# A change to a kernel

A Trainium2 kernel in raw Bass. Each change is traced through the code before it is run; then its result is given, and at the end why.

## The inputs

From the reference program:

~~~python
kernel_name = 'mk_prb_d1_jaxref_r8_c9dc63'
_drawn_inputs = setup_inputs
def setup_inputs(seed: int=0):
    np.random.seed(seed)
    _w = jnp.asarray
    def _L0_attn_setup():
        import jax, jax.numpy as jnp
        import numpy as np
        HEADS = 16
        SCALE = 8.0
        EPS = 1e-12
        def _l2norm(t):
            n = jnp.sqrt(jnp.sum(t * t, axis=-1, keepdims=True))
            return t / jnp.maximum(n, EPS)
        key = jax.random.key(seed)
        k0, k1, k2, k3, k4 = jax.random.split(key, 5)
        b, n, d = (1, 512, 128)
        w_scale = 1.0 / np.sqrt(d)
        return {'x': jax.random.normal(k0, (b, n, d), dtype=jnp.float32), 'Wq': jax.random.normal(k1, (d, d), dtype=jnp.float32) * w_scale, 'Wk': jax.random.normal(k2, (d, d), dtype=jnp.float32) * w_scale, 'Wv': jax.random.normal(k3, (d, d), dtype=jnp.float32) * w_scale, 'Wo': jax.random.normal(k4, (d, d), dtype=jnp.float32) * w_scale}
    _L0_attn_in = _L0_attn_setup()
    def _L0_ffn_setup():
        import jax, jax.numpy as jnp
        import numpy as np
        B, S, H, M, E, K = (4, 256, 128, 512, 8, 2)
        key = jax.random.key(seed)
        ks = jax.random.split(key, 6)
        x = jax.random.normal(ks[0], (B, S, H), dtype=jnp.float32)
        Wr = jax.random.normal(ks[1], (E, H), dtype=jnp.float32) * (1.0 / np.sqrt(H))
        W1 = jax.random.normal(ks[2], (E, M, H), dtype=jnp.float32) * np.sqrt(2.0 / (H + M))
        b1 = jax.random.normal(ks[3], (E, M), dtype=jnp.float32) * 1e-06
        W2 = jax.random.normal(ks[4], (E, H, M), dtype=jnp.float32) * np.sqrt(2.0 / (H + M))
        b2 = jax.random.normal(ks[5], (E, H), dtype=jnp.float32) * 1e-06
        return {'x': x, 'Wr': Wr, 'W1': W1, 'b1': b1, 'W2': W2, 'b2': b2}
    _L0_ffn_in = _L0_ffn_setup()
    _d = {'L0_attn_x': _L0_attn_in['x'], 'L0_attn_Wq': _L0_attn_in['Wq'], 'L0_attn_Wk': _L0_attn_in['Wk'], 'L0_attn_Wv': _L0_attn_in['Wv'], 'L0_attn_Wo': _L0_attn_in['Wo'], 'L0_ffn_Wr': _L0_ffn_in['Wr'], 'L0_ffn_W1': _L0_ffn_in['W1'], 'L0_ffn_b1': _L0_ffn_in['b1'], 'L0_ffn_W2': _L0_ffn_in['W2'], 'L0_ffn_b2': _L0_ffn_in['b2']}
    _x0 = _d['L0_attn_x']
    _d['L0_attn_x'] = jax.random.normal(jax.random.fold_in(jax.random.key(seed), 1), (16, 512, 128), dtype=_x0.dtype)
    del _x0
    return _d
def setup_inputs(seed=0):
    import zlib
    import numpy as np
    out = dict(_drawn_inputs(seed))
    spreads = {}
    factors = {}
    for name, (base, spread) in spreads.items():
        noise = np.random.default_rng([zlib.crc32(name.encode()), seed]).standard_normal(out[name].shape)
        drawn = base * np.exp(spread * noise) if base else spread * noise
        out[name] = jnp.asarray(drawn.astype(out[name].dtype))
    for name, factor in factors.items():
        out[name] = (out[name] * factor).astype(out[name].dtype)
    return out
~~~

## The kernel

This version passes the check below. Parts that the changes do not touch are left out, as marked.

~~~python
from contextlib import ExitStack
import concourse.bass as bass
from concourse import mybir
P = 128
ALU = mybir.AluOpType
ACT = mybir.ActivationFunctionType
AX = mybir.AxisListType
F32 = mybir.dt.float32
F16 = mybir.dt.float16
I32 = mybir.dt.int32
def build(nc, x, Wq, Wk, Wv, Wo, Wr, W1, b1, W2_, b2, out):
    NB, N, D = x.shape
    E, M, _ = W1.shape
    H, DH = 16, D // 16
    TB = N // P
    T = NB * TB
    QH, NQ = 4, H // 4
    MC = M // P
    TOPK = 2
# ... lines 20 to 24 left out
    HALF = NB // 2
    EARLY = (TOPK * HALF * N - E * (FT - 1) + FT - 1) // FT
    COVER = (TOPK * HALF * N + E * (FT - 1)) // FT
    BACK0 = COVER + 7
    MOVES = TB * TOPK
    SCALE, NORM_EPS, LN_EPS = 8.0, 1e-12, 1e-5
    UP = 64.0
    NQK = 2 * H
    WV0, WEND = E + 2 * D, E + 3 * D
    B1C, W2C, B2C = M, M + MC, 2 * M + MC
    WX = B2C + D
# ... lines 36 to 41 left out
    VW = 2 * DH + 2
    with ExitStack() as ctx:
# ... lines 44 to 53 left out
        xn_rows = dram("xn_rows", [NB, N, D])
        xn_cols = dram("xn_cols", [NB, D, N])
        slot_x = dram("slot_x", [SLOTS + E * FT, D])
        slot_y = dram("slot_y", [SLOTS, D])
        identf = sb("identf", [P, P])
        identh = sb("identh", [P, P], F16)
        before = sb("before", [P, P], F16)
        ones = sb("ones", [P, P], F16)
        causal = sb("causal", [P, P])
        zeros = sb("zeros", [P, D])
# ... lines 64 to 67 left out
        wo = sb("wo", [P, D])
        wexp = sb("wexp", [P, E, WX])
        b1n = sb("b1n", [E * MC, P])
        acc = sb("acc", [P, T, D])
        xs = sb("xs", [P, 2, 2, TB, D])
# ... lines 73 to 76 left out
        xns = sb("xns", [P, 2, TB, D])
# ... lines 78 to 85 left out
        sq = flat_prob[:, 2 * M:2 * M + 2 * TB * 2 * D].rearrange("p (s t c) -> p s t c", s=2, t=TB)
# ... lines 87 to 113 left out
        qn = sb("qn", [P, NQK, DH])
        dup = sb("dup", [P, TB, 2, H, 4 * DH], F16)
        qks = sb("qks", [P, 2, 2, NQ, N], F16)
        v = sb("v", [P, 2, TB * H, VW])
# ... lines 118 to 124 left out
        rows = sb("rows", [P, 2, TOPK, TB, D])
# ... lines 126 to 137 left out
        assert 2 * MC * FT + 2 * WX <= UN * UW and D == P and NB * TB * E == 512
        psum = ctx.enter_context(nc.psum_tensor("psum", [P, 8, 512], F32))
# ... lines 140 to 142 left out
        ps_pick = psum[:, 6, 3 * D:3 * D + FFN_TILES]
# ... lines 144 to 153 left out
        cleared, counts_read, ranks_read = sems("cleared counts_read ranks_read")
        residue_ready, later_ready = sems("residue_ready later_ready")
        gap_exp, = sems("gap_exp")
        pick_ready, picked, plan_ready = sems("pick_ready picked plan_ready")
        xt_in, proj_done, rn_done, qn_done, proj_evac = sems("xt_in proj_done rn_done qn_done proj_evac")
# ... lines 159 to 161 left out
        pv_done, o_evac, otr_done = sems("pv_done o_evac otr_done")
        rs_done, norm_done, ontr_done, ot_ready = sems("rs_done norm_done ontr_done ot_ready")
        outp_done, added, idx_ready, combined, stored = sems("outp_done added idx_ready combined stored")
# ... lines 165 to 168 left out
        def some(count):
            return not isinstance(count, int) or count > 0
        def counted_by(eng, count):
            return count if isinstance(count, int) else eng.to_reg(count)
        def known(i, value):
            return isinstance(i, int) and i == value
# ... lines 175 to 190 left out
        def attention(eng, body, between):
            for b in range(3):
                body(b, b % 2)
            with eng.Fori(1, HALF // 2 - 1) as i:
                body(2 * i + 1, 1)
                body(2 * i + 2, 0)
            body(HALF - 1, 1)
            between()
            body(HALF, 0, second=True)
            with eng.Fori(HALF // 2, NB // 2 - 2) as i:
                body(2 * i + 1, 1, second=True)
                body(2 * i + 2, 0, second=True)
            body(NB - 3, 1, second=True)
            body(NB - 2, 0, second=True)
            body(NB - 1, 1, second=True, last=True)
# ... lines 206 to 214 left out
        def _(sp):
# ... lines 216 to 242 left out
            sp.dma_start(wall[:, E:E + D], Wq).then_inc(w_in, 16)
            sp.dma_start(wall[:, E + D:WV0], Wk).then_inc(w_in, 16)
# ... lines 245 to 256 left out
            b2_all = b2.rearrange("e d -> (e d)").rearrange("(a e d) -> a e d", a=1, e=E).broadcast_to([P, E, D])
# ... lines 258 to 260 left out
            nothing = zeros[:].rearrange("p (a d) -> p a d", a=1).broadcast_to([P, SLOTS // P - TOPK * T, D])
            sp.dma_start(spare, nothing).then_inc(zeroed, 16)
            def load_rows(m, j):
                if some(8 * MOVES * (m - j)):
                    sp.wait_ge(moved[j], 8 * MOVES * (m - j))
                sp.dma_start(rows[:, j, 0], batch_rows(xn_rows, m)).then_inc(rows_in[j], 16)
            def turn_qk(b, t, par):
                tiles, units = counted_by(sp, TB * b + t + 1), counted_by(sp, UN * NQ * (b - 1))
# ... lines 269 to 287 left out
            for e in range(E):
                k = sp.value_load(last_i[0:1, e:e + 1], min_val=0, max_val=FFN_TILES + E - 1)
                nothing = zeros[:].rearrange("p (a d) -> p a d", a=1).broadcast_to([P, FJ, D])
# ... lines 291 to 295 left out
            def store_out(m):
                sp.wait_ge(added, m + 1)
                sp.dma_start(batch_rows(out, m), acc[:, at(TB * m, TB), :]).then_inc(stored, 16)
            def body(b, par, second=False, last=False):
                if not last:
# ... lines 301 to 304 left out
                if not (last or known(b, HALF - 1)):
                    if not known(b, NB - 2):
                        load_xt(b + 2)
                if not second:
                    if not (known(b, 0) or known(b, 1)):
                        load_rows(b + 1, 1 - par)
                else:
                    if not known(b, HALF):
                        count = counted_by(sp, MOVES * (b - 1))
                        sp.wait_ge(made, 1)
                        sp.wait_ge(combined, count)
                        store_out(b - HALF - 1)
# ... lines 317 to 324 left out
            def between():
                for j in range(2):
                    sp.wait_ge(moved[j], 8 * MOVES * HALF)
                for k in range(3):
                    load_tile(k, k % 2)
                load_rows(HALF + 1, 1)
                def step(k, s):
                    if isinstance(k, int) and k + 3 == EARLY:
                        for j in range(2):
                            sp.wait_ge(moved[j], 8 * MOVES * NB)
# ... lines 335 to 338 left out
                    if known(k, 3):
                        load_xt(HALF + 1)
                    if isinstance(k, int) and k < 4:
                        load_acc(T // 2 + T // 8 * k, T // 8)
                    if isinstance(k, int) and k % 3 == 1 and HALF + 1 + k // 3 < NB and k > 3:
                        load_rows(HALF + 1 + k // 3, (HALF + 1 + k // 3) % 2)
# ... lines 345 to 353 left out
            sp.wait_ge(combined, MOVES * NB)
# ... lines 355 to 358 left out
        def _(pool):
# ... lines 360 to 383 left out
            pool.memset(v[:, :, :, DH:DH + 1], 1.0)
# ... lines 385 to 391 left out
            def sum_squares(i):
                for s in range(2):
                    b = 2 * i + s
                    src = sq[:, s].rearrange("p t (h d) -> p t h d", d=DH)
# ... lines 396 to 415 left out
            def move(m, j, o, back, early=False):
                if o == 0:
                    before_it = 8 * MOVES * ((NB + m if back else m) - j)
                    if some(before_it):
                        pool.wait_ge(moved[j], before_it)
# ... lines 421 to 424 left out
                    if back:
                        count = counted_by(pool, MOVES * (m - 1))
# ... lines 427 to 454 left out
            def body(b, par, second=False, last=False):
                if known(b, HALF):
                    for s in range(2):
                        pool.wait_ge(y_out[s], 16 * ((FFN_TILES + 1 - s) // 2))
                for w in range(NQ):
                    n = NQ * b + w
                    for half in range(2):
# ... lines 462 to 473 left out
                        if known(b, 1) or known(b, 2):
                            first = 3 * MOVES // 2 * (b - 1) + 3 * slot // 2
                            order = [(k // MOVES, k // MOVES % 2, k % MOVES)
                                     for k in range(first, first + 3 * (slot + 1) // 2 - 3 * slot // 2)]
                        if known(b, HALF - 1):
                            order = [(b, par, 2 * slot), (b, par, 2 * slot + 1)] if slot < MOVES // 2 else \
                                [(HALF, 0, slot - MOVES // 2)]
                        if last:
                            order = [(b, par, o) for o in range(2 * slot, 2 * slot + 2)] if slot < MOVES // 2 else []
                        for m, j, o in order:
                            move(m, j, o, second)
            def between():
                for j in range(2):
                    for o in range(MOVES // 2 if j == 0 else 0, MOVES):
                        move(HALF + j, j, o, False)
                with pool.Fori(HALF // 2 + 1, NB // 2) as i:
                    for j in range(2):
                        for o in range(MOVES):
# ... lines 492 to 494 left out
                for j in range(2):
                    for o in range(MOVES):
                        move(j, j, o, True, early=True)
                with pool.Fori(1, HALF // 2) as i:
                    for j in range(2):
                        for o in range(MOVES):
# ... lines 501 to 503 left out
        def _(act):
# ... lines 505 to 527 left out
                        act.wait_ge(joint_done, TB * (2 * i + s - 3))
                    act.copy(xts[:, par, s], psum[:, s, :]).then_inc(xts_ready, 1)
                if not known(i, 0):
                    squares(i - 1, 0)
                if not known(i, NB // 2 - 1):
                    deviation(i + 1)
                if not known(i, 0):
                    squares(i - 1, 1)
                if not (known(i, 0) or known(i, 1)):
                    roots(i - 2)
                for k in range(2):
                    act.wait_ge(wtr_done, 2 * i + k + 1)
                    w = wexp[:, at(i), k * W2C:k * W2C + M]
                    act.copy(w, psum[:, 6 + k, :].rearrange("p (a m) -> p a m", a=1)).then_inc(wt_ready, 1)
            deviation(0)
            stage_a(act, step)
            for s in range(2):
                squares(NB // 2 - 1, s)
            roots(NB // 2 - 2)
            roots(NB // 2 - 1)
            def copy_o(k):
                act.wait_ge(pv_done, 2 * k + 2)
                if some(k):
                    act.wait_ge(otr_done, k)
                act.copy(osb, ps_o).then_inc(o_evac, 1)
            def body(b, par, second=False, last=False):
                for q in range(NQ):
                    n = NQ * b + q
                    for u in range(UN):
                        act.wait_ge(scored, UN * n + u + 1)
                        if u == 0:
                            if some(n - 1):
# ... lines 560 to 566 stand in the diff
                    if c % 2 == 0:
                        act.wait_ge(hid_done, 2 * k + c // 2 + 1)
                    if c == 0:
                        if some(k - 1):
                            act.wait_ge(y_done, k - 1)
                    act.activation(hs[:, s, c, :], psum[:, 2 * s + c // 2, (c % 2) * FT:(c % 2 + 1) * FT],
                                   ACT.Gelu, bias=ws[:, s, B1C + c:B1C + c + 1]).then_inc(gelu_done, 1)
            def between():
                copy_o(2 * HALF - 1)
                act.wait_ge(selected, T // ST)
                act.activation(gapx[:, 0, :], gap[:], ACT.Exp).then_inc(gap_exp, 1)
                expert_tiles(act, gelus)
            attention(act, body, between)
            copy_o(2 * NB - 1)
        @block.tensor
        def _(pe):
            pe.wait_ge(made, 2)
            def joint(i, par):
                for s in range(2):
                    pe.wait_ge(xts_ready, 2 * i + s + 1)
                    for t in range(TB):
                        tile = TB * (2 * i + s) + t
                        if some(tile - TB + 1):
                            pe.wait_ge(sq_ready, tile - TB + 1)
                        pe.matmul(psum[:, 2 + t, 0:WV0], xts[:, par, s, t * P:(t + 1) * P], wall[:, 0:WV0],
                                  start=True, stop=True).then_inc(joint_done, 1)
            def step(i, par, j):
                for s in range(2):
                    pe.wait_ge(xn_ready, 2 * i + s + 1)
                    if some(2 * i + s - 1):
                        pe.wait_ge(xts_ready, 2 * i + s - 1)
                    for t in range(TB):
# ... lines 599 to 614 left out
            def project(b, t):
                tile = TB * b + t
                if t == 0:
                    pe.wait_ge(xt_in, 16 * (b + 1))
                    if some(b - 2):
                        pe.wait_ge(added, b - 2)
                if not known(b, 0):
                    pe.wait_ge(proj_evac, tile - 1)
                bank = psum[:, t, :] if known(b, 0) else psum[:, 5 + t % 2, :]
                pe.matmul(bank[:, 0:3 * D], xt[:, t * P:(t + 1) * P], wall[:, E:WEND],
                          start=True, stop=True).then_inc(proj_done, 1)
            pairs = [v[:, i].rearrange("p (m j) x -> p m (j x)", j=2) for i in range(2)]
            def scores(b, par, w, u):
                n = NQ * b + w
                if w == 0 and u == 0:
                    for t in range(TB):
                        pe.wait_ge(qk_turned[t], 16 * (b + 1))
                if some(UN * n + u - 1):
                    pe.wait_ge(exp_done, UN * n + u - 1)
                s = score[(w + u) % 2]
                q = 2 * (w // 2) + u // 2
                if u == 4:
                    parts = [(2 * (w // 2) + ch, 2, ch * 2 * P, 2 * P, 2 * P) for ch in range(2)]
                elif u % 2 == 0:
                    parts = [(q, 0, 0, 0, N)]
                else:
                    parts = [(q, 1, P, P, N - P), (q, 3, 0, 3 * P, P)]
                for q, kt, col, first, cols in parts:
                    for r in range(2):
                        g = 64 * r + 32 * (w % 2)
                        mm = pe.matmul(s[:, r * N + col:r * N + col + cols], qks[g:g + 32, par, 1, q, kt * P:(kt + 1) * P],
                                       qks[g:g + 32, par, 0, q, first:first + cols], start=True, stop=True)
                mm.then_inc(scored, 1)
            def weigh(b, par, w, parts):
                n, odd = NQ * b + w, w % 2
                for i in parts:
                    kt, slot, col, first, cols = PARTS[i]
                    if i == 0:
                        if not odd and some(2 * b + w // 2):
                            pe.wait_ge(o_evac, 2 * b + w // 2)
                        pe.wait_ge(exp_done, UN * n + 3)
                    if i == 1:
                        pe.wait_ge(masked, 3 * n + 2)
                    if i == 2:
                        pe.wait_ge(masked, 3 * n + 3)
                    if i == 4:
                        pe.wait_ge(masked2, n + 1)
                    for g in range(QH):
                        ch, r = g // 2, g % 2
                        u = slot if slot == 4 else slot + 2 * ch
                        c = r * N + col + (ch * cols if slot == 4 else 0)
                        pair = QH * (w // 2) + g
                        lhs = pairs[par][:, kt * H // 2 + pair, odd * (DH + 1):odd * (DH + 1) + VW]
                        mm = pe.matmul(ps_o[32 * g:32 * g + VW, first:first + cols], lhs,
                                       prob[:, w % 2, KEPT[u], c:c + cols], start=(i == 0 and not odd),
                                       stop=(i == 4 and odd == 1), skip_group_check=True)
                if parts[-1] == 4:
                    mm.then_inc(pv_done, 1)
            def turn_o(k):
                pe.wait_ge(o_evac, k + 1)
                for t in range(TB):
                    mm = pe.transpose(ps_pc[:, t * P:(t + 1) * P], osb[:, t * P:(t + 1) * P], identf[:])
                mm.then_inc(otr_done, 1)
            def turn_on(b):
                pe.wait_ge(norm_done, 2 * (b + 1))
                for t in range(TB):
                    mm = pe.transpose(ps_pc[:, t * P:(t + 1) * P], on[:, t, :], identf[:])
                mm.then_inc(ontr_done, 1)
            def out_project(b, projected):
                pe.wait_ge(ot_ready, b + 1)
                pe.wait_ge(proj_evac, projected)
                for t in range(TB):
                    mm = pe.matmul(ps_pa[:, t * D:(t + 1) * D], ot[:, t * P:(t + 1) * P], wo[:],
                                   start=True, stop=True)
                mm.then_inc(outp_done, 1)
            pe.wait_ge(wv_in, 32)
            pe.wait_ge(xts_ready, NB)
            project(0, 0)
            project(0, 1)
            joint(NB // 2 - 1, 1)
            pe.wait_ge(sq_ready, T)
            project(0, 2)
            project(0, 3)
            pe.wait_ge(b1_in, 16)
            pe.wait_ge(wt_ready, 2 * (NB // 2))
            pe.transpose(psum[:, 6, 0:E * MC], b1n[:], identf[0:E * MC, 0:E * MC]).then_inc(btr_done, 1)
            def count_tokens():
                pe.wait_ge(bt_ready, 1)
                pe.wait_ge(selected, T // ST)
                for c in range(T * E // P):
                    mm = pe.matmul(ps_count[:, c * P:(c + 1) * P], flat_both[:, c * P:(c + 1) * P], ones[:],
                                   start=True, stop=True)
                mm.then_inc(counted, 1)
            def place_tokens():
                pe.wait_ge(totals_read, 1)
                pe.wait_ge(later_ready, 1)
                for c in range(T * E // P):
                    mm = pe.matmul(ps_count[:, E:2 * E], totals[:, c, :], residue[:], start=(c == 0),
                                   stop=(c == T * E // P - 1))
                for c in range(T * E // P // 2):
                    mm = pe.matmul(ps_count[:, 0:E], totals[:, c, :], residue[:], start=(c == 0),
                                   stop=(c == T * E // P // 2 - 1))
                mm.then_inc(counted, 1)
                pe.matmul(ps_pc, before[:], flat_both, start=True, stop=False)
                for c in range(T * E // P):
                    mm = pe.matmul(ps_pc, totals[:, c, :], later[:, c].rearrange("p t e -> p (t e)"),
                                   start=False, stop=(c == T * E // P - 1))
                mm.then_inc(placed, 1)
            flat_both = both[:].rearrange("p t e -> p (t e)")
            pe.wait_ge(proj_evac, TB)
            def body(b, par, second=False, last=False):
                if known(b, HALF):
                    pe.wait_ge(gelu_done, MC * FFN_TILES)
                    pe.wait_ge(ys_ready, FFN_TILES)
                for w in range(NQ):
                    weighs = not (w == 0 and (known(b, 0) or known(b, HALF)))
                    before_this = (b, par, w - 1) if w else (b - 1, 1 - par, NQ - 1)
# ... lines 732 to 747 stand in the diff
                        pe.matmul(ps_pick, pick[:], identh[:, 0:FFN_TILES], start=True, stop=True).then_inc(picked, 1)
                    scores(b, par, w, 1)
                    if weighs:
                        if w == 1:
                            pe.wait_ge(proj_evac, TB * (b + 1))
                            if known(b, 0):
                                pe.wait_ge(cleared, 1)
                        weigh(*before_this, [0])
                    scores(b, par, w, 2)
                    if known(b, 0) and w == 0:
# ... lines 758 to 787 stand in the diff
                pe.wait_ge(proj_evac, TB * (HALF + 1))
                pe.wait_ge(norm_done, 2 * HALF - 1)
                pe.wait_ge(added, HALF - 1)
                def turn_x(k, s):
                    pe.wait_ge(xg_in[s], 8 * (k - s) + 16)
                    if some(k - 1):
                        pe.wait_ge(xgt_ready, k - 1)
                    for j in range(FJ):
                        mm = pe.transpose(psum[:, 4 + s, j * P:(j + 1) * P], xg[:, s, j, :], identf[:])
                    mm.then_inc(xgtr_done, 1)
                def hidden(k, s):
                    pe.wait_ge(xgt_ready, k + 1)
                    pe.wait_ge(w1_ready, k + 1)
                    if some(MC * (k - 1)):
                        pe.wait_ge(gelu_done, MC * (k - 1))
                    for c in range(MC):
                        mm = pe.matmul(psum[:, 2 * s + c // 2, (c % 2) * FT:(c % 2 + 1) * FT],
                                       ws[:, s, c * P:(c + 1) * P], xgt[:, s, :], start=True, stop=True)
                        if c % 2:
                            mm.then_inc(hid_done, 1)
                def outputs(k, s):
                    pe.wait_ge(w2_ready, k + 1)
                    pe.wait_ge(gelu_done, MC * (k + 1))
                    if some(k - 1):
                        pe.wait_ge(ys_ready, k - 1)
                    for j in range(FJ):
                        for c in range(MC):
                            mm = pe.matmul(psum[:, 6 + s, j * D:(j + 1) * D], hs[:, s, c, j * P:(j + 1) * P],
                                           ws[:, s, W2C + c * D:W2C + (c + 1) * D],
                                           start=(c == 0), stop=(c == MC - 1))
                    mm.then_inc(y_done, 1)
# ... lines 819 to 828 left out
            weigh(NB - 1, 1, NQ - 1, range(5))
            pe.wait_ge(norm_done, 2 * NB - 1)
            turn_o(2 * NB - 1)
            turn_on(NB - 1)
            pe.wait_ge(added, NB - 1)
            out_project(NB - 1, TB * NB)
        @block.vector
        def _(dve):
# ... lines 837 to 903 left out
                    ins.then_inc(xn_ready, 1)
            def step(i, par, j):
                normalise(i, par)
                if not known(i, NB // 2 - 1):
                    statistics(i + 1, 1 - par, j + par)
                if known(i, 3):
                    dve.wait_ge(made, 3)
                if par == 1 and not known(i, 1):
                    select(j - 1, 0)
                if par == 0 and not (known(i, 0) or known(i, 2)):
                    select(j - 2, 1)
            statistics(0, 0, 0)
            dve.wait_ge(made, 2)
            dve.tensor_reduce(mark[:, 0, :], identf[:].rearrange("p (j e) -> p e j", e=E), AX.X, ALU.add)\
                .then_inc(residue_ready, 1)
            dve.wait_ge(residue_ready, 1)
            dve.tensor_copy(residue[:], mark[:, 0, :]).then_inc(residue_ready, 1)
            stage_a(dve, step)
            steps = NB
            def next_step():
                nonlocal steps
                steps += 1
                return steps
            def scale_of(b):
                if some(TB * b):
                    dve.wait_ge(qn_done, TB * b)
                dve.tensor_scalar(rnb[:], norms[:, at(TB * b, TB), :], NORM_EPS / UP, None, ALU.max)\
                    .then_inc(rn_done, 1)
                dve.wait_ge(rn_done, 2 * b + 1)
                dve.reciprocal(rnb[:], rnb[:]).then_inc(rn_done, 1)
            def prepare(b, par, t):
# ... lines 935 to 942 stand in the diff
                if some(b):
                    dve.wait_ge(qk_turned[t], 16 * b)
                bank = psum[:, t, :] if known(b, 0) else psum[:, 5 + t % 2, :]
# ... lines 946 to 953 stand in the diff
                def twice(ap):
                    return ap.rearrange("p h (a d) -> p h a d", a=1).broadcast_to([P, H, 2, DH])
                q32, k32 = twice(qn[:, 0:H, :]), twice(qn[:, H:NQK, :])
                dve.tensor_copy(q_to[:, :, :, 0, :], q32)
                dve.tensor_copy(k_to[:, :, 0, :, :], k32).then_inc(hi_done, 1)
# ... lines 959 to 964 stand in the diff
            for t in range(TB):
                prepare(0, 0, t)
            for c in range(TOPK):
                select(T // ST - 1, c)
            dve.wait_ge(btr_done, 1)
            dve.tensor_copy(wexp[:, :, B1C:W2C], psum[:, 6, 0:E * MC].rearrange("p (e c) -> p e c", e=E))\
                .then_inc(bt_ready, 1)
            dve.wait_ge(counted, 1)
            dve.tensor_copy(totals.rearrange("p c n -> p (c n)"), ps_count).then_inc(totals_read, 1)
            dve.memset(ps_o, 0.0).then_inc(cleared, 1)
            def stepped(ins):
                ins.then_inc(r_step, 1)
                dve.wait_ge(r_step, next_step())
            sizes = cnt[:, 1, :, E:]
            def segments():
                dve.wait_ge(counted, 2)
                dve.tensor_copy(counts[:], ps_count[:, 0:2 * E].rearrange("p (c e) -> p c e", c=2)).then_inc(counts_read, 1)
                dve.wait_ge(counts_read, 1)
                dve.tensor_copy(cnti[:, 0], counts[:, 0])
                stepped(dve.tensor_scalar(cnti[:, 1:3], counts[:], float(FT - 1), None, ALU.add))
                stepped(dve.tensor_scalar(cnti[:], cnti[:], FSH, FSH, ALU.logical_shift_right, ALU.logical_shift_left))
                stepped(dve.tensor_copy(upto[:, 1:4], cnti[:]))
                stepped(dve.tensor_tensor(sizes, upto[:, 1:4], upto[:, 0:3], ALU.subtract))
                level, shift = 1, 1
                while shift < E:
                    stepped(dve.tensor_tensor(cnt[:, level + 1, :, E:], cnt[:, level, :, E:],
                                              cnt[:, level, :, E - shift:2 * E - shift], ALU.add))
                    level, shift = level + 1, 2 * shift
                running = cnt[:, level, :, E:]
                whole, part = running[:, 0, E - 1:E], running[:, 1, E - 1:E]
                dve.tensor_copy(ends[:, 0], running[:, 0])
# ... lines 996 to 1015 left out
            def places():
                dve.wait_ge(placed, 1)
                dve.wait_ge(norms_ready, NB)
                for h in range(2):
                    some_tiles = slice(h * T // 2, (h + 1) * T // 2)
                    ranks = ps_pc.rearrange("p (t e) -> p t e", e=E)[:, some_tiles, :]
                    def of_half(ap):
                        return ap[:, h:h + 1, :].broadcast_to([P, T // 2, E])
                    dve.tensor_tensor(logits[:, some_tiles, :], ranks, of_half(upto[:, 1:3]), ALU.is_ge)
                    dve.tensor_tensor(place[:, some_tiles, :], ranks, of_half(begins), ALU.add).then_inc(ranks_read, 1)
                    dve.wait_ge(ranks_read, h + 1)
                    stepped(dve.tensor_tensor(logits[:, some_tiles, :], logits[:, some_tiles, :], of_half(jumps), ALU.mult))
                    stepped(dve.tensor_tensor(place[:, some_tiles, :], place[:, some_tiles, :], logits[:, some_tiles, :],
                                              ALU.add))
            def find_slots():
                for c in range(TOPK):
                    dve.tensor_tensor(mine, hot[:, c], place, ALU.mult).then_inc(r_step, 1)
                    dve.wait_ge(r_step, next_step())
                    with nc.allow_low_precision(reason="one number that isn't zero, and whole"):
                        dve.tensor_reduce(slots[:, :, c], mine, AX.X, ALU.add).then_inc(r_step, 1)
                    dve.wait_ge(r_step, next_step())
                dve.sem_inc(routed, 1)
# ... lines 1038 to 1042 left out
            def write_plan():
                dve.wait_ge(picked, 1)
                dve.tensor_copy(tile_i[:], ps_pick).then_inc(plan_ready, 1)
            def mask2(n, q):
                dve.wait_ge(exp_done, UN * (n + 1))
                p = prob[:, q % 2, QH, :].rearrange("p (g c) -> p g c", g=QH)[:, :, 0:P]
                dve.tensor_tensor(p, p, causal[:].rearrange("p (a c) -> p a c", a=1).broadcast_to([P, QH, P]), ALU.mult)\
                    .then_inc(masked2, 1)
            def divide(k, half):
                dve.wait_ge(otr_done, k + 1)
                o = ps_pc.rearrange("p (t c x) -> p t c x", t=TB, c=QH)
                if some(k):
                    dve.wait_ge(norm_done, k)
                dve.reciprocal(rs[:], o[:, :, :, DH:VW:DH + 1]).then_inc(rs_done, 1)
                dve.wait_ge(rs_done, k + 1)
                to = on.rearrange("p t (h c j d) -> p t h c j d", h=2, c=QH, j=2)[:, :, half]
                dve.tensor_tensor(to, o[:, :, :, 0:VW].rearrange("p t c (j y) -> p t c j y", j=2)[:, :, :, :, 0:DH],
                                  rs[:].rearrange("p t c (j a) -> p t c j a", a=1).broadcast_to([P, TB, QH, 2, DH]),
                                  ALU.mult).then_inc(norm_done, 1)
            def add_attention(b, combines):
                dve.wait_ge(outp_done, b + 1)
                if some(combines):
                    dve.wait_ge(combined, combines)
                if known(b, 0):
                    dve.wait_ge(acc_in, 16)
                a = acc[:, at(TB * b, TB), :]
                dve.tensor_tensor(a, ps_pa.rearrange("p (t d) -> p t d", t=TB), a, ALU.add).then_inc(added, 1)
            def combine(m, j, part):
                for o in part:
                    c, t = o // TB, o % TB
                    if o == part[0]:
                        count = counted_by(dve, 8 * MOVES * (NB + m - j) + 16 * MOVES)
                        dve.wait_ge(made, 1)
                        dve.wait_ge(moved[j], count)
                    if c:
                        count = counted_by(dve, MOVES * m + o - TB + 1)
                        dve.wait_ge(made, 1)
                        dve.wait_ge(combined, count)
                    a = acc[:, at(TB * m + t), :]
                    r = rows[:, j, c, t:t + 1, :]
                    dve.scalar_tensor_tensor(out=a, in0=r, scalar=gate[:, c, at(TB * m + t)], in1=a,
                                             op0=ALU.mult, op1=ALU.add).then_inc(combined, 1)
# ... lines 1085 to 1126 stand in the diff
                        write_plan()
            def between():
                mask2(NQ * HALF - 1, NQ - 1)
                dve.wait_ge(gap_exp, 1)
                dve.tensor_scalar(gapx[:, 1], gapx[:, 0], 1.0, None, ALU.add).then_inc(r_step, 1)
                dve.wait_ge(r_step, next_step())
                dve.reciprocal(gate[:, 0], gapx[:, 1]).then_inc(r_step, 1)
                dve.wait_ge(r_step, next_step())
                dve.tensor_tensor(gate[:, 1], gate[:, 0], gapx[:, 0], ALU.mult).then_inc(r_step, 1)
                dve.wait_ge(r_step, next_step())
                dve.wait_ge(b2_in, 16)
                dve.wait_ge(bt_ready, 1)
                dve.wait_ge(wt_ready, 2 * (NB // 2))
                dve.wait_ge(pv_done, NQ * HALF - 1)
                def copy_w1(k, s):
                    e = dve.value_load(tile_i[0:1, at(k)], min_val=0, max_val=E - 1)
                    if some(k - 1):
                        dve.wait_ge(hid_done, 2 * (k - 1))
                        dve.wait_ge(gelu_done, MC * (k - 1))
                    dve.tensor_copy(ws[:, s:s + 1, 0:W2C], wexp[:, at(e), 0:W2C]).then_inc(w1_ready, 1)
                    return e
                def copy_w2(k, s, e):
                    if some(k - 1):
                        dve.wait_ge(y_done, k - 1)
                        dve.wait_ge(ys_ready, k - 1)
                    dve.tensor_copy(ws[:, s:s + 1, W2C:WX], wexp[:, at(e), W2C:WX]).then_inc(w2_ready, 1)
                def copy_x(k, s):
                    dve.wait_ge(xgtr_done, k + 1)
                    if some(2 * (k - 1)):
                        dve.wait_ge(hid_done, 2 * (k - 1))
                    dve.tensor_copy(xgt[:, s, :], psum[:, 4 + s, 0:FT]).then_inc(xgt_ready, 1)
                def copy_y(k, s):
# ... lines 1159 to 1161 left out
                    bias = ws[:, s:s + 1, B2C:WX].broadcast_to([P, FJ, D])
# ... lines 1163 to 1181 left out
                dve.wait_ge(added, HALF - 1)
                with dve.Fori(0, HALF // 2) as i:
                    for h in range(6):
                        step(BACK0 + 6 * i + h, h % 2)
                        combine(2 * i + h // 3, h // 3, [(0, 1, 2), (3, 4, 5), (6, 7)][h % 3])
                for k in range(BACK0 + 3 * HALF, FFN_TILES):
# ... lines 1188 to 1191 left out
            n = NQ * NB
            mask2(n - 1, NQ - 1)
            divide(2 * NB - 1, 1)
            dve.wait_ge(ontr_done, NB)
            dve.wait_ge(outp_done, NB - 1)
            dve.tensor_copy(ot, ps_pc).then_inc(ot_ready, 1)
            add_attention(NB - 1, MOVES * NB)
# ... lines 1199 to 1215 left out
~~~

## The check

Each version is built for the chip and then run in the instruction-level simulator with its race detector on. The run must end, and the outputs must be finite and agree with the reference within bounds. A version can fail by a data race, a semaphore race, a deadlock, NaN or inf, wrong values, a read of memory that it has not written, or a refusal by the build. The simulator fills memory that was never written with NaN and refuses most reads of bytes that still belong to an earlier tile. The race detector takes semaphore waits and drains, with what follows from them, as order. Queue order serves between TensorE's matmuls and transposes, except in the row-tile case below; on another engine it does not order a compute instruction's write after an earlier compute instruction's read, whatever the distance. It also counts as data races, when nothing orders them, two engines on one PSUM bank and 32-partition quadrant, reads included; two matmuls from different row tiles of one tiling mode into one bank and quadrant; and two Pool instructions in which different Q7 cores both read or both write the same 16 partitions, the cores being counted from each operand's start partition. A wait on an engine's compute instruction covers its earlier compute instructions. Most reads of SBUF or PSUM bytes last written under another tensor's name are refused, padding included.

## Change 1, to the kernel above

~~~diff
--- before.py
+++ after.py
@@ -560,7 +560,7 @@
                                 act.wait_ge(pv_done, n - 1)
                         act.activation(prob[:, q % 2, KEPT[u], :], score[(q + u) % 2], ACT.Exp,
                                        scale=SCALE / UP ** 2).then_inc(exp_done, 1)
-                        if u == 3 and q % 2 == 0 and not (q == 0 and (known(b, 0) or known(b, HALF))):
+                        if u == 3 + q // 2 and q % 2 == 0 and not (q == 0 and (known(b, 0) or known(b, HALF))):
                             copy_o(2 * b + q // 2 - 1)
             def gelus(k, s):
                 for c in range(MC):
@@ -732,16 +732,19 @@
                     scores(b, par, w, 0)
                     if known(b, 0) and w == 3:
                         pe.wait_ge(ranks_read, 2)
-                    if w == 1 and not known(b, 0):
+                    if w == 0 and not last:
+                        project(b + 1, 0)
+                    elif w == 1 and known(b, 0):
+                        pe.wait_ge(counts_read, 1)
+                        project(b + 1, 1)
+                    elif w == 1 and not known(b, 0):
                         if some(2 * b - 1):
                             pe.wait_ge(norm_done, 2 * b - 1)
                         turn_o(2 * b - 1)
-                    elif w == 3:
-                        if some(2 * b):
-                            pe.wait_ge(norm_done, 2 * b)
-                        if some(b):
-                            pe.wait_ge(ot_ready, b)
-                        turn_o(2 * b)
+                    elif w == 2 and not last:
+                        project(b + 1, 2)
+                    elif w == 3 and not known(b, 0):
+                        out_project(b - 1, TB * (b + 1) if last else TB * (b + 2) - 1)
                     if known(b, 1) and w == 2:
                         pe.wait_ge(pick_ready, 1)
                         pe.wait_ge(proj_evac, TB * (b + 1) + 2)
@@ -758,30 +761,29 @@
                         count_tokens()
                     if weighs:
                         weigh(*before_this, [1, 2])
-                    if not last:
-                        if w == 1:
-                            if known(b, 0):
-                                pe.wait_ge(counts_read, 1)
+                    scores(b, par, w, 3)
+                    if w == 2 and not last:
+                        if known(b, 1):
+                            pe.wait_ge(plan_ready, 1)
+                        project(b + 1, 3)
+                    elif weighs:
+                        weigh(*before_this, [3, 4])
+                    scores(b, par, w, 4)
+                    if w == 0 and not last:
+                        if known(b, 0):
+                            place_tokens()
+                        else:
                             project(b + 1, 1)
-                        elif w == 2:
-                            if known(b, 1):
-                                pe.wait_ge(plan_ready, 1)
-                            project(b + 1, 3)
-                    if w == 3 and not known(b, 0):
-                        out_project(b - 1, TB * (b + 1) if last else TB * (b + 2))
-                    scores(b, par, w, 3)
-                    if weighs:
+                    elif w == 1 and not known(b, 0):
+                        turn_on(b - 1)
+                    elif w == 2 and not last:
                         weigh(*before_this, [3, 4])
-                    if w == 1 and not known(b, 0):
-                        turn_on(b - 1)
-                    scores(b, par, w, 4)
-                    if not last:
-                        if w == 0:
-                            project(b + 1, 0)
-                            if known(b, 0):
-                                place_tokens()
-                        elif w == 1:
-                            project(b + 1, 2)
+                    elif w == 3:
+                        if some(2 * b):
+                            pe.wait_ge(norm_done, 2 * b)
+                        if some(b):
+                            pe.wait_ge(ot_ready, b)
+                        turn_o(2 * b)
             def between():
                 weigh(HALF - 1, 1, NQ - 1, range(5))
                 pe.wait_ge(o_evac, 2 * HALF)
@@ -935,8 +937,6 @@
                 tile = TB * b + t
                 if t == 0:
                     dve.wait_ge(rn_done, 2 * b + 2)
-                    if some(NQ * (b - 1)):
-                        dve.wait_ge(pv_done, NQ * (b - 1))
                 dve.wait_ge(proj_done, tile + 1)
                 if some(tile):
                     dve.wait_ge(dup_done, tile)
@@ -946,8 +946,6 @@
                 scale = rnb[:, t, :].rearrange("p (h a) -> p h a", a=1).broadcast_to([P, NQK, DH])
                 dve.tensor_tensor(qn[:], bank[:, 0:2 * D].rearrange("p (h d) -> p h d", d=DH), scale, ALU.mult)\
                     .then_inc(qn_done, 1)
-                dve.tensor_copy(v[:, par, t * H:(t + 1) * H, 0:DH], bank[:, 2 * D:3 * D].rearrange("p (h d) -> p h d", d=DH))\
-                    .then_inc(proj_evac, 1)
                 dve.wait_ge(qn_done, tile + 1)
                 q_to = dup[:, t, 0].rearrange("p h (a b d) -> p h a b d", a=2, b=2)
                 k_to = dup[:, t, 1].rearrange("p h (a b d) -> p h a b d", a=2, b=2)
@@ -959,6 +957,10 @@
                 dve.wait_ge(hi_done, tile + 1)
                 dve.tensor_tensor(q_to[:, :, :, 1, :], q32, q_to[:, :, :, 0, :], ALU.subtract)
                 dve.tensor_tensor(k_to[:, :, 1, :, :], k32, k_to[:, :, 0, :, :], ALU.subtract).then_inc(dup_done, 1)
+                if t == 0 and some(NQ * (b - 1)):
+                    dve.wait_ge(pv_done, NQ * (b - 1))
+                dve.tensor_copy(v[:, par, t * H:(t + 1) * H, 0:DH], bank[:, 2 * D:3 * D].rearrange("p (h d) -> p h d", d=DH))\
+                    .then_inc(proj_evac, 1)
             select(T // ST - 2, 1)
             dve.wait_ge(norms_ready, 1)
             scale_of(0)
@@ -1085,42 +1087,51 @@
             def body(b, par, second=False, last=False):
                 for w in range(NQ):
                     n = NQ * b + w
-                    if not (w == 0 and (known(b, 0) or known(b, HALF))):
-                        mask2(n - 1, (w - 1) % NQ)
                     if w == 0:
                         if not last:
                             scale_of(b + 1)
+                        if not (known(b, 0) or known(b, HALF)):
+                            mask2(n - 1, NQ - 1)
+                        if not last:
                             prepare(b + 1, 1 - par, 0)
                     elif w == 1:
-                        if not known(b, 0):
-                            divide(2 * b - 1, 1)
                         if known(b, 0):
                             segments()
                         if not last:
                             prepare(b + 1, 1 - par, 1)
+                        mask2(n - 1, 0)
+                        if not known(b, 0):
+                            divide(2 * b - 1, 1)
+                    elif w == 2:
                         if not known(b, 0):
                             dve.wait_ge(ontr_done, b)
                             if some(b - 1):
                                 dve.wait_ge(outp_done, b - 1)
                             dve.tensor_copy(ot, ps_pc).then_inc(ot_ready, 1)
-                    elif w == 2:
+                        if known(b, 0):
+                            places()
                         if not last:
-                            if known(b, 0):
-                                places()
                             prepare(b + 1, 1 - par, 2)
+                        mask2(n - 1, 1)
+                    else:
+                        if not last:
                             prepare(b + 1, 1 - par, 3)
-                    else:
+                        if not known(b, 0):
+                            before_it = MOVES * b if known(b, HALF) else MOVES * b - MOVES // 2
+                            add_attention(b - 1, before_it if second else 0)
+                        mask2(n - 1, 2)
+                    if second and not known(b, HALF) and w in (1, 3):
+                        if w == 3:
+                            dve.wait_ge(added, b)
+                        combine(b - 1, 1 - par, range(MOVES // 4 * (w - 1), MOVES // 4 * (w + 1)))
+                    if w == 3:
+                        if known(b, 0):
+                            find_slots()
                         if some(b):
                             dve.wait_ge(ontr_done, b)
                         divide(2 * b, 0)
-                        if not known(b, 0):
-                            add_attention(b - 1, MOVES * b if second else 0)
-                    if second and not known(b, HALF) and w in (1, 2):
-                        combine(b - 1, 1 - par, range(MOVES // 2 * (w - 1), MOVES // 2 * w))
                     if last and w == 3:
                         combine(b, par, range(MOVES))
-                    if known(b, 0) and w == 3:
-                        find_slots()
                     if known(b, 1) and w == 0:
                         pick_tiles()
                     if known(b, 1) and w == 1:
~~~

### Trace

1. The hunks, in order.
 - ACT: `copy_o(2b)` moves from after u==3 to after u==4 in q==2; touches `osb`, `ps_o`, `o_evac`.
 - PE, after `scores(..., 0)`: `project(b+1,0)` in w0, `project(1,1)` for b=0 in w1, `turn_o(2b-1)` stays in w1, `project(b+1,2)` in w2, `out_project` in w3 with `TB*(b+2)-1`.
 - PE, later in the slot: `project(b+1,3)` after scores 3 of w2; `project(b+1,1)` ends w0; `turn_on` ends w1; `turn_o(2b)` ends w3; in w2 `weigh [3,4]` goes behind scores 4.
 - `prepare`: the `v` copy, `proj_evac` and the `pv_done` wait go to the end.
 - DVE body: `mask2`, `divide`, `ot` copy, `places`, `prepare`, `add_attention`, `combine` and `find_slots` are reordered; the second half of `combine` moves to w3 behind `add_attention`.

2. ACT hunk. `copy_o(2b)` waits `pv_done` 4b+2, that is weigh(b,1). In PE slot w2 that weigh ends after scores 4, with no dependence on a copy: it is odd, so it skips `o_evac`. ACT issues exp u4 first, which needs only scores 4. Had the copy stayed at u3, exp 4 would merely wait. The next user, weigh(b,2)[0] in w3, waits `o_evac` 4b/2+1 = 2b+1, exactly this copy. `copy_o(2b-1)` stays at w0,u3 and needs weigh(b-1,3), which PE issues after scores 3. Closed by `act.wait_ge(pv_done, 2 * k + 2)`.

3. Projection banks. Tile t goes to `5 + t % 2`, waiting `proj_evac >= tile-1`. For b=1: project(2,0) is tile 8, waits 7, so tile 6 (bank 5) is out; tile 9 waits 8 (tile 7, bank 6); tile 10 waits 9 (tile 8); tile 11 waits 10 (tile 9). `proj_evac` is now the last instruction of `prepare`, and covers the earlier `qn` read of the same bank. Bank reuse is ordered.

4. Does `out_project` with one evacuation fewer collide? For b=1 it waits 11: tiles 0..10, so t=2 (bank 5) is out and t=3 (bank 6) may still be read. This is safe if `ps_pa` is bank 5. The line defining it (140 to 142) is left out. Printed evidence: `project` waits `added` only at t==0, before bank 5 is written, while other scratch regions seem to take bank 6: `ps_pick` is `psum[:, 6, ...]`, and `ps_count` is released by `counts_read` before t=1. That fits bank 5, although an added wait at t==0 would order bank 6 as well. A small doubt remains here.

5. Reuse of `ps_pa`: project(b+2,0) in the next body waits `added >= b`, which `add_attention(b-1)` in w3 gives. In the last body there is no projection; out_project(NB-2) waits `ot_ready` NB-1, an instruction behind add(NB-3) on DVE, and that wait covers it.

6. b=0 by hand. PE: project(1,0), scores 1 and 2, count_tokens, scores 3 and 4, place_tokens. DVE sets `totals_read` before its body, then does prepare(1,0). In w1 `segments` waits `counted` 2, met by place_tokens; it raises `counts_read`, PE does project(1,1), DVE prepares tile 5, then `mask2(0,0)`. In w2 `places` reads `ps_pc`; the next writer is turn_o(0) at the end of w3, behind `pe.wait_ge(ranks_read, 2)`. `find_slots` uses `r_step`, whose numbers are drawn in program order; the order of find_slots and divide does not matter, as divide uses `rs_done` and `norm_done`.

7. b=1: pick. DVE `write_plan` stands at the end of w1 and waits `picked`. PE must reach w2: turn_o(1) needs `norm_done` 1 (b=0) and `o_evac` 2; weigh(1,0)[4] needs mask2(4,0), earlier in DVE w1; turn_on(0) needs `norm_done` 2, the divide(1,1) earlier in DVE w1; project(2,2) needs `proj_evac` 9; the pick needs 10, tile 9, prepared in DVE w1. No cycle. Project(2,3) in bank 6 waits `plan_ready`.

8. A middle trip b for a cycle.
 - w0: DVE does `scale_of`, mask2 of the previous unit, then prepare(b+1,0), whose end waits `pv_done` 4b. Of DVE's work in w0, weigh(b-1,3) needs only that mask2; it also waits for ACT's exps, Pool's masks and `proj_evac` of older tiles. If mask2 stood behind prepare it would hang; it stands in front.
 - w1: prepare(b+1,1) is fed by PE's end of w0; mask2 feeds weigh(b,0); divide(2b-1) needs turn_o in w1, before that weigh.
 - w2: `ontr_done` b comes from PE's end of w1; prepare(b+1,2) from project after scores 0; mask2 feeds the delayed weigh(b,1)[3,4].
 - w3: prepare(b+1,3) from PE w2; `outp_done` b from out_project after scores 0, needing `proj_evac` 4(b+2)-1 from DVE w2 and `ot_ready` b; mask2 for weigh(b,2); then divide(2b) from turn_o at PE's end of w3.
 ACT's u0 in w3 waits `pv_done` n-1, weigh(b,1), met at the end of PE w2, and scores(w3,0) needs exps only through u3 of w2. Every arrow points back.

9. `ps_pc` and `on`. Order of contents: turn_o(2b-1), read by divide; turn_on(b-1) waits `norm_done` 2b; read by the `ot` copy; turn_o(2b) waits `norm_done` 2b and `ot_ready` b; the next turn_o(2b+1) waits `norm_done` 2b+1. Divide(2b,0) rewrites `on` behind `ontr_done` b. The `ot` rewrite waits `outp_done` b-1. Closed.

10. `prepare` hazards. `v[par]` was read by batch b-2, whose weighs end at `pv_done` 4(b-1); the moved wait still precedes the write, and t=1..3 follow it on DVE. Readers wait `proj_evac` TB*(b+1) before weigh. Does anyone take `dup_done` as saying `v` is written? Among printed lines only `prepare` waits it, for `qn`; SP's turning lines are left out but move `dup`. The Trainium skill says the DRAIN does not make a same-engine read-after-write safe; here `qn` keeps `qn_done`, `dup` keeps `hi_done`, and the late copy reads only PSUM written by PE.

11. `acc` ordering, second half. MOVES = 8. At b=HALF: 8*HALF combines exist from `between`, and the wait is 8b. At b=HALF+1: w1 combines o=0..3 of batch HALF, making 8*HALF+4; add_attention waits 8b-4 = 8*HALF+4. Then `dve.wait_ge(added, b)` precedes o=4..7, so the read of `acc` after the add is ordered. The o=4 wait, 8(b-1)+1, is met. In the last body the same holds, then combine(NB-1) and add with 8*NB. Ranges: `2*(w-1)` to `2*(w+1)` give 0..4 and 4..8, full coverage.

12. Consumers of `combined`, now later. SP in body b waits 8(b-1), complete at body b-1's w3. Pool's move waits 8(m-1). Its default order is left out; even if it fetched m=b+1 in w2, waiting 8b, DVE's w3 combine comes before divide and needs only PE through out_project, which uses masks of w1 and earlier. No hang. `store_out` of a first-half batch still waits `added`; the end waits `combined` 8*NB.

13. Half boundary. PE `between` waits `proj_evac` 4(HALF+1), `norm_done` 2*HALF-1 and `added` HALF-1, all produced by body HALF-1 on DVE. Body HALF waits `ys_ready` and `gelu_done` before banks 0 to 3, 6 and 7 are used; bank 5's last `xgt` copy preceded `hidden` by `xgt_ready`. The w0 weigh is skipped on PE, mask2 on DVE, and copy_o on ACT alike. In the last body w2 takes `elif weighs` after scores 3, so weigh(NB-1,1)[3,4] is issued once.

14. Weighing. No printed line yields a fault: waits match moved producers and no cycle appears. The riskiest new access is `out_project` writing `ps_pa` while t=3 is still unevacuated in bank 6; it closes by `TB * (b + 2) - 1` if `ps_pa` is bank 5, as the `added` wait at t==0 suggests. The second is the combine after the add, closed by `dve.wait_ge(added, b)`. The forecast is a pass, with a bank conflict as the alternative.

Verdict before the run: it passes the check (chance of passing: 83 in 100).

### Result

The version passed the check. It also gave the right result on a Trainium2 chip.

## Why change 1 passed

A near version deadlocked:

~~~text
DeadlockException: Deadlock detected!
simulate(): machine quiescent with 24 timeline(s) still parked — deadlock:
  Core 0: DVE waits for an instruction of its own.
  The program has branches, so an instruction said to be still to come may never run.
  Core 0: DVE is stuck at I-9700 (TensorTensor, kernel.py:1071): combined (Sem178) is 68 and must be >= 72. DVE I-9617 (TensorScalarPtr, kernel.py:1085) adds 1 on each pass of its loop, and DVE is stuck in that loop at I-9700; 47 more instructions would add to it.
  Core 0: PE is stuck at I-6475 (Matmult, kernel.py:668): masked2 (Sem167) is 38 and must be >= 39. DVE I-9553 (TensorTensor, kernel.py:1051) adds 1 on each
~~~

From that version to this one:

~~~diff
--- before.py
+++ after.py
@@ -1118,7 +1118,10 @@
                             prepare(b + 1, 1 - par, 3)
                         if not known(b, 0):
-                            add_attention(b - 1, MOVES * b if second else 0)
+                            before_it = MOVES * b if known(b, HALF) else MOVES * b - MOVES // 2
+                            add_attention(b - 1, before_it if second else 0)
                         mask2(n - 1, 2)
                     if second and not known(b, HALF) and w in (1, 3):
+                        if w == 3:
+                            dve.wait_ge(added, b)
                         combine(b - 1, 1 - par, range(MOVES // 4 * (w - 1), MOVES // 4 * (w + 1)))
                     if w == 3:
~~~

The place most likely to break was the addition of attention into `acc` in the second half, because `combine` for one batch is now split between w == 1 and w == 3 with `add_attention` between the two parts.

The code decides it: DVE cannot wait for increments that only its own later instructions make. With MOVES = 8, entering body b (past HALF) `combined` stands at 8(b-1). The w == 1 part adds 4, so 8b-4 is all that exists when `add_attention(b - 1, ...)` runs. The line `before_it = MOVES * b if known(b, HALF) else MOVES * b - MOVES // 2` asks for just that; at b = HALF all 8·HALF exist already from `between`.

The near version asked for `MOVES * b`. Its message fits b = 9: `combined` is 68 = 72 - 4 and "must be >= 72", with DVE waiting "for an instruction of its own". PE's wait for `masked2` 39 follows, since `mask2(n - 1, 2)` stands behind the blocked add: 4·9 + 3 = 39.

The other added line, `dve.wait_ge(added, b)`, orders the w == 3 combines after the add that wrote `acc`. What its absence alone would do is not run; the near version stopped before it could show.

The trace in hindsight. Step 11 decided it: it counted 8·HALF + 4 against `8b-4` and saw that the `added` wait orders the later combines. Step 4 rested on the left-out definition of `ps_pa`, with "if `ps_pa` is bank 5"; the simulator's pass shows no bank conflict there, while the placement itself remains unprinted. Steps 10 and 12 also leaned on left-out lines, SP's turning code and Pool's default `order`; the pass settles that no deadlock or race came of them in the check. Step 8's finding that no cycle appears is confirmed by the run.

To carry over. When a block of same-engine increments is split around an instruction that waits on their semaphore, recount how many precede that wait in program order, and check that the later part waits for the instruction now ahead of it.
